# A change to a kernel

A Trainium2 kernel in Tile for eight cores. Each change is traced through the code before it is run; then its result is given, and at the end why.

## The inputs

From the reference program:

~~~python
kernel_name = 'mk_vit_tower_cls_d1_tok_img1024_r4_1e375f'
~~~

The reference program's inputs, by name, type and shape, before any split over the cores:

~~~text
x: bfloat16 [8, 512, 256, 4]
cls_tok: bfloat16 [1, 1, 256]
L0_tok_weight: bfloat16 [256, 4]
L0_tok_weighted_sum: bfloat16 [256, 256]
L0_attn_w_qkv: bfloat16 [768, 256]
L0_attn_b_qkv: bfloat16 [768]
L0_attn_w_out: bfloat16 [256, 256]
L0_attn_b_out: bfloat16 [256]
L0_ffn_W_router: bfloat16 [256, 8]
L0_ffn_W_gate: bfloat16 [8, 256, 512]
L0_ffn_b_gate: bfloat16 [8, 512]
L0_ffn_W_up: bfloat16 [8, 256, 512]
L0_ffn_b_up: bfloat16 [8, 512]
L0_ffn_W_out: bfloat16 [8, 512, 256]
L0_ffn_b_out: bfloat16 [8, 256]
~~~

## The kernel

This version passes the check below. Parts that the changes do not touch are left out, as marked.

~~~python
import numpy as np
import ml_dtypes
# ... lines 3 to 8 stand in the diff
ACT = mybir.ActivationFunctionType
OP = mybir.AluOpType
AX = mybir.AxisListType
NTOK = 513
NP = 528
NQ = 544
NG = 65
TT = 88
E = 8
HALVES = [(0, 257), (257, 271)]
NEWTON = 2
PIECES = [(0, 2), (2, 2), (4, 2)]
def input_shard_spec():
    return {"x": (("core_a", "core_b", "hbm"), None, None, None)}
def _consts():
    q = np.arange(128)
    ident = np.eye(128)
# ... lines 26 to 38 stand in the diff
        tc.tile_pool(name="ps", bufs=4, space=bass.MemoryType.PSUM) as ps,
    ):
        def pst(name, tag="m"):
            return ps.tile([128, 512], F32, name=name, tag=tag, bufs=4 if tag == "m" else 2)
        def psb(name, tag="m"):
            return ps.tile([128, 1024], BF, name=name, tag=tag, bufs=4 if tag == "m" else 2)
# ... lines 45 to 52 stand in the diff
                cc.wait_inc(sem, inc, acquire=[dst[:]])
        for i, (t0, nt) in enumerate(PIECES):
            for t in range(nt):
# ... lines 56 to 62 stand in the diff
        xin = ins["x"].rearrange("a (t p) i d -> p (a t) (i d)", p=128)
        cst = sb.tile([128, cnp.shape[1]], BF, name="cst")
        ws = sb.tile([128, 2, 256], BF, name="ws")
        wd = sb.tile([128, 2, 4], BF, name="wd")
        nc.sync.dma_start(out=wd[:], in_=ins["L0_tok_weight"].rearrange("(k p) d -> p k d", p=128))
        nc.scalar.dma_start(out=cst[:], in_=cdram[:, :])
        nc.sync.dma_start(out=ws[:], in_=ins["L0_tok_weighted_sum"].rearrange("(k p) i -> p k i", p=128))
        for t in range(2):
            pool.dma_start(out=xs[:, t, :], in_=xin[:, t, :])
        for t in range(2, 4):
            nc.sync.dma_start(out=xs[:, t, :], in_=xin[:, t, :])
        ident = cst[:, 0:128]
# ... lines 75 to 80 stand in the diff
        nc.sync.dma_start(out=wqkv[:], in_=ins["L0_attn_w_qkv"].rearrange("(k p) c -> p k c", p=128))
        wor = sb.tile([128, 2, 256], BF, name="wor")
        nc.sync.dma_start(out=wor[:], in_=ins["L0_attn_w_out"].rearrange("(k p) c -> p k c", p=128))
        bqkv = ins["L0_attn_b_qkv"]
        bq = sb.tile([8, 32], BF, name="bq")
        nc.sync.dma_start(out=bq[:], in_=bqkv[0:256].rearrange("(h c) -> h c", c=32))
# ... lines 87 to 89 left out
        nc.sync.dma_start(out=bo[:], in_=ins["L0_attn_b_out"].rearrange("(a c) -> a c", a=1))
        wr = sb.tile([128, 2, 8], BF, name="wr")
        nc.sync.dma_start(out=wr[:], in_=ins["L0_ffn_W_router"].rearrange("(k p) e -> p k e", p=128))
        bgu = sb.tile([64, 128], BF, name="bgu")
        nc.sync.dma_start(out=bgu[0:32, :], in_=ins["L0_ffn_b_gate"].rearrange("e (m p) -> (e m) p", p=128))
        nc.sync.dma_start(out=bgu[32:64, :], in_=ins["L0_ffn_b_up"].rearrange("e (m p) -> (e m) p", p=128))
        bout = sb.tile([8, 256], BF, name="bout")
        nc.sync.dma_start(out=bout[:], in_=ins["L0_ffn_b_out"][:, :])
# ... lines 98 to 103 stand in the diff
        warm = sb.tile([128, 512], BF, name="warm")
        dve.memset(warm[:], 0.0)
        wps = pst("warmps", "acc")
        for _ in range(8):
# ... lines 108 to 113 stand in the diff
        dve.memset(xT[:, :, 0:1], 0.0)
        dve.memset(xT[:, :, NTOK:NP], 0.0)
        hn = sb.tile([128, 2, NQ], BF, name="hn")
        dve.memset(hn[:, :, NP:NQ], 0.0)
        wo = sb.tile([128, 2, 512], BF, name="wo")
# ... lines 119 to 126 left out
        for d in range(4):
            dve.tensor_scalar(out=dg[:, 0, d, :], in0=ident, scalar1=wdf[:, 0, d:d + 1], scalar2=None, op0=OP.mult)
            act.mul(dg[:, 1, d, :], ident, wdf[:, 1, d:d + 1])
        wemb = sb.tile([128, 2, 4, 256], BF, name="wemb")
        for oc in range(2):
            for ic in range(2):
                p = pst("wembp")
                pe.matmul(p[:, :], lhsT=ws[:, oc, ic * 128:(ic + 1) * 128], rhs=dg[:, oc].rearrange("p d o -> p (d o)"), start=True, stop=True)
                eng = act.copy if ic == 0 else dve.tensor_copy
                eng(out=wemb[:, ic, :, oc * 128:(oc + 1) * 128], in_=p[:, :].rearrange("p (d o) -> p d o", d=4))
        h32 = sb.tile([128, 2, NP], F32, name="h32")
        h16 = sb.tile([128, 2, NP], BF, name="h16")
        for t in range(4):
            p = psb("xtp")
            xv = xs[:, t, :].rearrange("p (i d) -> p i d", d=4)
            for ic in range(2):
                for d in range(4):
                    k = ic * 4 + d
                    pe.transpose(p[:, k * 128:(k + 1) * 128], xv[:, ic * 128:(ic + 1) * 128, d], ident)
            eng = act.copy if t % 2 == 1 else dve.tensor_copy
            eng(out=xT[:, :, 1 + t * 128:1 + (t + 1) * 128], in_=p[:, :].rearrange("p (k n) -> p k n", k=8))
        def embed(c0, cn, oc):
            p = pst("hp")
            for k in range(8):
                pe.matmul(p[:, 0:cn], lhsT=wemb[:, k // 4, k % 4, oc * 128:(oc + 1) * 128], rhs=xT[:, k, c0:c0 + cn],
                          start=(k == 0), stop=(k == 7 and c0 > 0), skip_group_check=True)
            if c0 == 0:
                pe.matmul(p[:, 0:1], lhsT=clsr[0:1, oc * 128:(oc + 1) * 128], rhs=onerow[:, 0:1], start=False, stop=True, skip_group_check=True)
            act.copy(out=h16[:, oc, c0:c0 + cn], in_=p[:, 0:cn])
            dve.tensor_copy(out=h32[:, oc, c0:c0 + cn], in_=p[:, 0:cn])
        def ln_var(sq, nt, tag):
            var = pst("var", tag)
            for t in range(nt):
                for oc in range(2):
                    pe.matmul(var[0:TT, t:t + 1], lhsT=sq[:, oc, t * TT:(t + 1) * TT], rhs=ones[:, 0:1], start=(oc == 0), stop=(oc == 1), skip_group_check=True)
            return var
        def ln_rstd(var, nt, rs, y32=None):
            x_ = wk.tile([TT, 6], F32, name="lnx")[:, 0:nt]
            y_ = (wk.tile([TT, 6], F32, name="lny") if y32 is None else y32)[:, 0:nt]
            a_ = wk.tile([TT, 6], F32, name="lna")[:, 0:nt]
            dve.tensor_scalar(out=x_, in0=var[0:TT, 0:nt], scalar1=1e-5, scalar2=None, op0=OP.add)
            yield
            dve.tensor_scalar(out=a_.bitcast(I32), in0=x_.bitcast(I32), scalar1=1, scalar2=None, op0=OP.arith_shift_right)
            yield
            dve.tensor_scalar(out=y_.bitcast(I32), in0=a_.bitcast(I32), scalar1=-1.0, scalar2=float(0x5F3759DF), op0=OP.mult, op1=OP.add)
            yield
            for it in range(NEWTON):
                dve.tensor_tensor(out=a_, in0=y_, in1=y_, op=OP.mult)
                yield
                dve.scalar_tensor_tensor(out=a_, in0=a_, scalar=-0.5, in1=x_, op0=OP.mult, op1=OP.mult)
                yield
                if it == NEWTON - 1:
                    dve.scalar_tensor_tensor(out=rs[:, 0, 0:nt], in0=a_, scalar=1.5, in1=y_, op0=OP.add, op1=OP.mult)
                dve.scalar_tensor_tensor(out=y_, in0=a_, scalar=1.5, in1=y_, op0=OP.add, op1=OP.mult)
                yield
            dve.tensor_tensor(out=rs[:, 1, 0:nt], in0=y_, in1=rs[:, 0, 0:nt], op=OP.subtract)
            yield
        def ln_bcast(rs, t0, nt, tag):
            rb = pst("rb", tag)
            for t in range(nt):
                for k in range(2):
                    pe.matmul(rb[:, t * TT:(t + 1) * TT], lhsT=rs[:, k, t0 + t:t0 + t + 1].to_broadcast([TT, 128]), rhs=ident[0:TT, 0:TT], start=(k == 0), stop=(k == 1), skip_group_check=True)
            return rb[:, 0:nt * TT].unsqueeze(1).to_broadcast([128, 2, nt * TT])
        hc1 = sb.tile([128, 2, NP], F32, name="hc1", tag="hc")
        sq1 = sb.tile([128, 2, NP], BF, name="sq1", tag="sq")
        def mean1(c0, cn):
            mean = pst("mean", "t")
            for oc in range(2):
                pe.matmul(mean[:, 0:cn], lhsT=ones[:], rhs=h16[:, oc, c0:c0 + cn], start=(oc == 0), stop=(oc == 1))
            return mean
        def center1(mean, c0, cn):
            dve.tensor_tensor(out=hc1[:, :, c0:c0 + cn], in0=h32[:, :, c0:c0 + cn], in1=mean[:, 0:cn].unsqueeze(1).to_broadcast([128, 2, cn]), op=OP.subtract)
# ... lines 199 to 203 left out
        ma = mean1(*HALVES[0])
        center1(ma, *HALVES[0])
        embed(*HALVES[1], 1)
        square1(*HALVES[0])
        mb = mean1(*HALVES[1])
# ... lines 209 to 215 stand in the diff
            n = len(grp)
            p = psb("wop", tag)
            for j, (sid, off) in enumerate(grp):
                for oc in range(2):
                    pe.transpose(p[:, j * 256 + oc * 128:j * 256 + (oc + 1) * 128], wo[:, oc, off:off + 128], ident)
            eng(out=wsh[:, a:a + n, :], in_=p[:, 0:n * 256].rearrange("p (s c) -> p s c", s=n))
# ... lines 222 to 225 left out
        for kc in range(2):
            p = psb("wtp", "t")
            for k in range(6):
                pe.transpose(p[:, k * 128:(k + 1) * 128], wqkv[:, k, kc * 128:(kc + 1) * 128], ident)
            wtp.append(p)
        windows(0, act.copy, "acc")
        var1 = ln_var(sq1, 6, "acc")
        for kc, p in enumerate(wtp):
            act.copy(out=wqT[:, kc, :], in_=p[:, 0:256])
            for dup in range(2):
                act.copy(out=wkT[:, kc, :, dup, :], in_=p[:, 256:512].rearrange("c (g d) -> c g d", d=16))
            act.copy(out=wvT[:, kc].rearrange("c d g -> c g d"), in_=p[:, 512:768].rearrange("c (g d) -> c g d", d=16))
        rs1 = wk.tile([TT, 2, 6], BF, name="lnrs")
        lnc = ln_rstd(var1, 6, rs1)
        next(lnc)
        blkf = sb.tile([128, 8], F32, name="blkf")
        dve.tensor_copy(out=blkf[:], in_=blk)
        lq = sb.tile([8, 4, 32], BF, name="lq")
        dve.tensor_copy(out=lq[:], in_=bq[:].unsqueeze(1).to_broadcast([8, 4, 32]))
        next(lnc)
        lk = sb.tile([16, 8, 16], BF, name="lk")
        dve.tensor_copy(out=lk[:], in_=bkv[:, 0, :].unsqueeze(1).to_broadcast([16, 8, 16]))
        lvt = sb.tile([16, 16], BF, name="lvt")
        p = psb("lvp", "acc")
        pe.transpose(p[0:16, 0:16], bkv[:, 1, :], ident[0:16, 0:16])
        dve.tensor_copy(out=lvt[:], in_=p[0:16, 0:16])
        next(lnc)
        par16 = sb.tile([16, 2], F32, name="par16")
        dve.tensor_reduce(out=par16[:], in_=d16[0:16, :].rearrange("p (a t) -> p t a", t=2), axis=AX.X, op=OP.add)
        next(lnc)
        lv = sb.tile([16, 4, 2, 16], BF, name="lv")
        for d2 in range(2):
            dve.tensor_scalar(out=lv[:, :, d2, :], in0=lvt[:].unsqueeze(1).to_broadcast([16, 4, 16]), scalar1=par16[:, d2:d2 + 1], scalar2=None, op0=OP.mult)
            next(lnc)
        pair = sb.tile([16, 8], BF, name="pair")
        dve.tensor_tensor(out=pair[:], in0=d16[0:16, 0:16:2], in1=d16[0:16, 1:16:2], op=OP.add)
        next(lnc)
        bT = sb.tile([128, 32], F32, name="bT")
        p = pst("btp", "acc")
        pe.matmul(p[:, 0:8], lhsT=lq[:].rearrange("k a b -> k (a b)"), rhs=ident[0:8, 0:8], start=True, stop=True, skip_group_check=True)
        pe.matmul(p[:, 8:24], lhsT=lk[:].rearrange("k a b -> k (a b)"), rhs=ident[0:16, 0:16], start=True, stop=True, skip_group_check=True)
        pe.matmul(p[:, 24:32], lhsT=lv[:].rearrange("k a b c -> k (a b c)"), rhs=pair[:], start=True, stop=True, skip_group_check=True)
        dve.tensor_copy(out=bT[:], in_=p[:, 0:32])
        windows(4, act.copy, "t")
        for _ in lnc:
# ... lines 271 to 273 left out
        for oc in range(2):
            pe.matmul(p[:, oc:oc + 1], lhsT=bo[0:1, oc * 128:(oc + 1) * 128], rhs=onerow[:, 0:1], start=True, stop=True, skip_group_check=True)
        dve.tensor_copy(out=boT[:], in_=p[:, 0:2])
        bguT = sb.tile([128, 64], F32, name="bguT")
        p = psb("bgp", "acc")
        pe.transpose(p[:, 0:64], bgu[:, :], ident[0:64, 0:64])
        act.copy(out=bguT[:], in_=p[:, 0:64])
        nident = sb.tile([128, 128], BF, name="nident")
        act.mul(nident[:], ident, -1.0)
        for (t0, nt) in ((0, 3), (3, 3)):
            c0, cn = t0 * TT, nt * TT
            rbb = ln_bcast(rs1, t0, nt, "m")
            dve.tensor_tensor(out=hn[:, :, c0:c0 + cn], in0=hc1[:, :, c0:c0 + cn], in1=rbb, op=OP.mult)
        windows(8, act.copy)
        for oc in range(2):
# ... lines 289 to 323 left out
        def scores(j, half):
            t0, t1 = blocks[j]
# ... lines 326 to 328 left out
            for t in (range(t0, t0 + 3) if half == 0 else range(t0 + 3, t1)):
                for b in range(4):
                    for sp in range(2):
                        g = (2 * t + sp) * 4 + b
                        c = ((t - t0) * 4 + b) * 16
                        pe.matmul(s_[64 * sp:64 * sp + 64, c:c + 16], lhsT=qxv[:, g, :], rhs=kd[:, g, :], start=(t == t0 and b == 0), stop=False,
                                  skip_group_check=True, tile_position=(0, 64 * sp))
        def rowmax(j):
            m = st[j]["m"]
            mx = wk.tile([128, 24], BF, name="smx")
# ... lines 339 to 354 left out
        def transp(j):
# ... lines 356 to 359 left out
            pt = wk.tile([128, 6, 128], BF, name="ptile")
            act.copy(out=pt[:, 0:nb, :], in_=tp[:, 0:nb * 128].rearrange("p (t c) -> p t c", c=128))
            st[j]["pt"] = pt
        def attend(j):
            t0, t1 = blocks[j]
            pt = st[j]["pt"]
            ov = pst("ov", "acc")
            i0, i1 = 4 * t0, min(4 * t1, NG)
            for t in range(t0, t1):
                for k8 in range(8):
# ... lines 370 to 373 left out
                    pe.matmul(ov[64 * s:64 * s + 64, (i - i0) * 16:(i - i0 + 1) * 16], lhsT=vxv[:, kap, :], rhs=pt[:, t - t0, k8 * 16:(k8 + 1) * 16],
                              start=True, stop=True, skip_group_check=True, tile_position=(0, 64 * s))
# ... lines 376 to 381 left out
        def vxd(k):
            dve.tensor_scalar(out=vx[:, :, k, :], in0=vd[:], scalar1=blkf[:, k:k + 1], scalar2=None, op0=OP.mult)
# ... lines 384 to 410 left out
        transp(2)
        oall_copy(0)
        windows(16, dve.tensor_copy)
        oall_copy(1)
        windows(20, dve.tensor_copy)
# ... lines 416 to 426 stand in the diff
        for h in range(16):
            for par in range(2):
                s = (h + 8 * par) % 16
                base = 32 * h + (h + 8 * par) // 16
                jobs.append((h, par, s, base, 33 if par == 0 else 32))
# ... lines 432 to 440 stand in the diff
                for (h, par, sid, r0, nu) in jobs:
                    lo, hi = max(r0, c0), min(r0 + nu, c0 + cn)
                    if lo < hi:
                        a = par + 2 * (lo - r0)
                        n = hi - lo
                        pe.matmul(y[:, yo + lo - c0:yo + hi - c0], lhsT=wsh[:, wpos[sid], oc * 128:(oc + 1) * 128], rhs=oall[:, (h % 2) * 8 + h // 2, a:a + 2 * (n - 1) + 1:2],
                                  start=first, stop=False, skip_group_check=True)
                        first = False
# ... lines 449 to 664 stand in the diff
~~~

## The check

Each version is built for the chip and then run in the instruction-level simulator with its race detector on. The run must end, and the outputs must be finite and agree with the reference within bounds. A version can fail by a data race, a semaphore race, a deadlock, NaN or inf, wrong values, a read of memory that it has not written, or a refusal by the build. The simulator fills memory that was never written with NaN and refuses most reads of bytes that still belong to an earlier tile. Tile gives a tile its slot at its first write; tiles of one tag take their slots in the order in which the code first writes them, while other ready work may be reordered; a deadlock over slots is found when the kernel is built.

## Change 1, to the kernel above

~~~diff
--- before.py
+++ after.py
@@ -3,6 +3,8 @@
 import concourse.bass as bass
 from concourse import mybir
 BF = mybir.dt.bfloat16
+F16 = mybir.dt.float16
+U16 = mybir.dt.uint16
 F32 = mybir.dt.float32
 U32 = mybir.dt.uint32
 I32 = mybir.dt.int32
@@ -26,13 +28,26 @@
     blk = (q[:, None] // 16 == np.arange(8)[None, :]).astype(np.float64)
     iota8 = np.tile(np.arange(8)[None, :], (128, 1))
     d16 = (q[:, None] % 16 == np.arange(16)[None, :]).astype(np.float64)
-    return np.concatenate([ident, blk, iota8, d16], 1).astype(ml_dtypes.bfloat16)
+    tri = (q[:, None] < np.arange(TT)[None, :]).astype(np.float64)
+    i128 = np.tile(q[None, :], (128, 1))
+    i16 = np.tile(np.arange(16)[None, :], (128, 1))
+    ct = np.tile((np.arange(8)[:, None] - np.arange(8)[None, :] + 6).reshape(1, 64), (128, 1))
+    dec = np.tile(np.array([[0] + [-1] * 8]), (128, 1))
+    return np.concatenate([ident, blk, iota8, d16, tri, i128, i16, ct, dec, q[:, None]], 1).astype(ml_dtypes.bfloat16)
+def _consts16():
+    q = np.arange(128)
+    rep2 = 2.0 * (q[:, None] % 16 == q[None, :] % 16)
+    itok = np.tile(np.arange(NP)[None, :], (128, 1))
+    tok = q[:, None] + TT * np.arange(6)[None, :]
+    return np.concatenate([rep2, itok, tok], 1).astype(np.float16)
 def kernel(tc, ins, outs):
     nc = tc.nc
     out = outs[0]
     pe, dve, act, pool = nc.tensor, nc.vector, nc.scalar, nc.gpsimd
     cnp = _consts()
     cdram = nc.inline_tensor(cnp, name="consts_tbl")
+    cnp16 = _consts16()
+    cdram16 = nc.inline_tensor(cnp16, name="consts16_tbl")
     with (
         tc.tile_pool(name="sb", bufs=1) as sb,
         tc.tile_pool(name="wk", bufs=2) as wk,
@@ -45,8 +60,8 @@
         groups8 = [list(range(8))]
         mine = [sb.tile([TT, nt, 256], BF, name=f"mine{i}") for i, (t0, nt) in enumerate(PIECES)]
         with tc.manual_schedule():
-            _compute(tc, nc, ins, cnp, cdram, sb, wk, pst, psb, mine)
-        every = [sb.tile([TT, 8, nt * 256], BF, name=f"every{i}", tag=("u1", "u2", "eC")[i]) for i, (t0, nt) in enumerate(PIECES)]
+            _compute(tc, nc, ins, cnp, cdram, cnp16, cdram16, sb, wk, pst, psb, mine)
+        every = [sb.tile([TT, 8, nt * 256], BF, name=f"every{i}", tag=("u2", "u3", "eC")[i]) for i, (t0, nt) in enumerate(PIECES)]
         with tc.collective(replica_groups=groups8, shared_outs=[ev[:] for ev in every], sems=3) as cc:
             for sem, dst, src in zip(cc.sems, every, mine):
                 inc = cc.remote_dma_broadcast_einops(dst[:], src[:].rearrange("p t f -> p (t f)"), remote_sem=sem, repeat="R p f -> S p R f")
@@ -56,7 +71,7 @@
                 lo = (t0 + t) * TT
                 n = min(TT, NTOK - lo)
                 nc.sync.dma_start(out=out[:, lo:lo + n, :].rearrange("r p f -> p r f"), in_=every[i][0:n, :, t * 256:(t + 1) * 256])
-def _compute(tc, nc, ins, cnp, cdram, sb, wk, pst, psb, mine):
+def _compute(tc, nc, ins, cnp, cdram, cnp16, cdram16, sb, wk, pst, psb, mine):
     pe, dve, act, pool = nc.tensor, nc.vector, nc.scalar, nc.gpsimd
     if True:
         xs = sb.tile([128, 4, 1024], BF, name="xs", tag="u2")
@@ -75,6 +90,14 @@
         blk = cst[:, 128:136]
         iota8 = cst[:, 136:144]
         d16 = cst[:, 144:160]
+        co = 160
+        tri = cst[:, co:co + TT]
+        i128 = cst[:, co + TT:co + TT + 128]
+        co += TT + 128
+        i16 = cst[:, co:co + 16]
+        ctab = cst[:, co + 16:co + 80]
+        dec9 = cst[:, co + 80:co + 89]
+        iop = cst[:, co + 89:co + 90]
         clsr = sb.tile([1, 256], BF, name="clsr")
         nc.sync.dma_start(out=clsr[:], in_=ins["cls_tok"].rearrange("a b c -> (a b) c"))
         wqkv = sb.tile([128, 6, 256], BF, name="wqkv")
@@ -98,6 +121,14 @@
         wg = sb.tile([128, E, 2, 512], BF, name="wg")
         wu = sb.tile([128, E, 2, 512], BF, name="wu")
         wf = sb.tile([128, E, 4, 256], BF, name="wf")
+        c16 = sb.tile([128, cnp16.shape[1]], F16, name="c16")
+        nc.sync.dma_start(out=c16[:], in_=cdram16[:, :])
+        rep2 = c16[:, 0:128]
+        itok = c16[:, 128:128 + NP]
+        tokv = c16[:, 128 + NP:134 + NP]
+        bge = sb.tile([8, 8, 128], BF, name="bge")
+        nc.sync.dma_start(out=bge[:, 0:4, :].rearrange("e m p -> e (m p)"), in_=ins["L0_ffn_b_gate"][:, :])
+        nc.sync.dma_start(out=bge[:, 4:8, :].rearrange("e m p -> e (m p)"), in_=ins["L0_ffn_b_up"][:, :])
         for e0, e1 in ((0, 2), (2, 5), (5, 8)):
             for (w, nm) in ((wg, "W_gate"), (wu, "W_up"), (wf, "W_out")):
                 nc.sync.dma_start(out=w[:, e0:e1].rearrange("p e k m -> p (e k) m"), in_=ins["L0_ffn_" + nm][e0:e1].rearrange("e (k p) m -> p (e k) m", p=128))
@@ -108,6 +139,15 @@
             pe.matmul(wps[:, :], lhsT=warm[:, 0:128], rhs=warm[:, :], start=True, stop=True, skip_group_check=True)
         ones = sb.tile([128, 128], BF, name="ones")
         dve.memset(ones[:], 1.0 / 256.0)
+        nones = sb.tile([128, 128], BF, name="nones")
+        dve.memset(nones[:], -1.0 / 256.0)
+        onesb = sb.tile([TT, TT], BF, name="onesb")
+        dve.memset(onesb[:], 1.0)
+        hnp = sb.tile([128, 3 * NP, 2], BF, name="hnp")
+        pool.memset(hnp[:, 0:NP, :], 0.0)
+        pool.memset(hnp[:, 2 * NP:3 * NP, :], 0.0)
+        o9 = sb.tile([TT, 9], I32, name="o9")
+        pool.memset(o9[:], 0)
         onerow = sb.tile([1, 208], BF, name="onerow")
         dve.memset(onerow[:], 1.0)
         xT = sb.tile([128, 8, NP], BF, name="xT", tag="u3")
@@ -209,7 +249,7 @@
         center1(mb, *HALVES[1])
         square1(*HALVES[1])
         sets = [(s, 128 + 16 * s) for s in range(16)] + [(16 + s, 16 * s - 128) for s in range(9, 16)]
-        wsh = sb.tile([128, 23, 256], BF, name="wsh")
+        wsh = sb.tile([128, 23, 256], BF, name="wsh", tag="wsh")
         wpos = {sid: j for j, (sid, _) in enumerate(sets)}
         def windows(a, eng, tag="t"):
             grp = sets[a:a + 4]
@@ -416,11 +456,9 @@
         attend(2)
         oall_copy(2)
         dve.tensor_scalar(out=oall[:, :, 64], in0=oall[:, :, 64], scalar1=blkf[:, 0:1], scalar2=None, op0=OP.mult)
-        h1 = sb.tile([128, 2, NP], F32, name="h1")
         h1b = sb.tile([128, 2, NP], BF, name="h1b")
         hlo = sb.tile([128, 2, NP], BF, name="hlo")
         hhi = sb.tile([128, 2, NP], BF, name="hhi")
-        hn2 = sb.tile([128, 2, NP], BF, name="hn2")
         hc2 = sb.tile([128, 2, NP], F32, name="hc2", tag="hc")
         sq2 = sb.tile([128, 2, NP], BF, name="sq2", tag="sq")
         jobs = []
@@ -432,9 +470,12 @@
                 if s > 8:
                     jobs.append((h, par, 16 + s, base + 1, 32))
         rows = [(t0 * TT, nt * TT) for (t0, nt) in PIECES]
+        ys = [None] * 3
+        def yview(pi):
+            return ys[pi][:, :].rearrange("p (o n) -> p o n", o=2)[:, :, 0:rows[pi][1]]
         def outproj(pi):
             c0, cn = rows[pi]
-            y = pst("y")
+            y = ys[pi] = pst("y")
             first = True
             for oc in range(2):
                 yo = oc * 256
@@ -449,216 +490,332 @@
                     yield
                 if c0 + cn > NTOK:
                     pe.matmul(y[:, yo + NTOK - c0:yo + cn], lhsT=warm[0:8, 0:128], rhs=warm[0:8, 0:c0 + cn - NTOK], start=False, stop=False, skip_group_check=True)
-            yv = y[:, :].rearrange("p (o n) -> p o n", o=2)[:, :, 0:cn]
-            dve.tensor_tensor(out=h1b[:, :, c0:c0 + cn], in0=yv, in1=h32[:, :, c0:c0 + cn], op=OP.add)
-            dve.tensor_tensor(out=h1[:, :, c0:c0 + cn], in0=yv, in1=h32[:, :, c0:c0 + cn], op=OP.add)
+            dve.tensor_tensor(out=h1b[:, :, c0:c0 + cn], in0=yview(pi), in1=h32[:, :, c0:c0 + cn], op=OP.add)
         def mean2(pi):
             c0, cn = rows[pi]
-            mean = pst("mean", "t")
             for oc in range(2):
-                pe.matmul(mean[:, 0:cn], lhsT=ones[:], rhs=h1b[:, oc, c0:c0 + cn], start=(oc == 0), stop=(oc == 1))
-            return mean
-        def center2(mean, pi):
+                for kc in range(2):
+                    pe.matmul(ys[pi][:, oc * 256:oc * 256 + cn], lhsT=nones[:], rhs=h1b[:, kc, c0:c0 + cn], start=False, stop=(kc == 1), skip_group_check=True)
+        def center2(pi):
             c0, cn = rows[pi]
-            dve.tensor_tensor(out=hc2[:, :, c0:c0 + cn], in0=h1[:, :, c0:c0 + cn], in1=mean[:, 0:cn].unsqueeze(1).to_broadcast([128, 2, cn]), op=OP.subtract)
+            dve.tensor_tensor(out=hc2[:, :, c0:c0 + cn], in0=yview(pi), in1=h32[:, :, c0:c0 + cn], op=OP.add)
+            act.copy(out=hhi[:, :, c0:c0 + cn], in_=hc2[:, :, c0:c0 + cn])
             act.activation(sq2[:, :, c0:c0 + cn], hc2[:, :, c0:c0 + cn], ACT.Square)
-            act.copy(out=hhi[:, :, c0:c0 + cn], in_=hc2[:, :, c0:c0 + cn])
-            pool.tensor_tensor(out=hlo[:, :, c0:c0 + cn], in0=hc2[:, :, c0:c0 + cn], in1=hhi[:, :, c0:c0 + cn], op=OP.subtract)
+        def lowpart(pi):
+            c0, cn = rows[pi]
+            dve.tensor_tensor(out=hlo[:, :, c0:c0 + cn], in0=hc2[:, :, c0:c0 + cn], in1=hhi[:, :, c0:c0 + cn], op=OP.subtract)
+        NV = [TT] * 5 + [NTOK - 5 * TT]
+        mx = sb.tile([TT, 6, 8], F32, name="mx")
+        ix = sb.tile([TT, 6, 8], U32, name="ix")
+        oh = sb.tile([TT, 2, 6, 8], BF, name="oh")
+        ohm = sb.tile([TT, 2, 6, 8], F32, name="ohm")
+        rk = sb.tile([TT, 2, 6], I32, name="rk")
+        rlo = sb.tile([TT, 2, 6], I32, name="rlo")
+        rlf = sb.tile([TT, 2, 6], F32, name="rlf")
+        rhi = sb.tile([TT, 2, 6], I32, name="rhi")
+        w0 = sb.tile([TT, 2, 6], F32, name="w0")
+        asl = sb.tile([TT, 2, 6, 128], F16, name="asl")
+        zps = [None] * 3
+        def logits(pi):
+            p = zps[pi] = pst("lg", "t")
+            for j in range(2):
+                for k in range(4):
+                    t = 2 * pi + j
+                    pe.matmul(p[0:TT, j * 8:j * 8 + 8], lhsT=(hhi, hlo)[k // 2][:, k % 2, t * TT:(t + 1) * TT], rhs=wr[:, k % 2, :], start=(k == 0), stop=(k == 3), skip_group_check=True)
+        def front(pi):
+            p = zps[pi]
+            for j in range(2):
+                dve.max(out=mx[:, 2 * pi + j, :], in_=p[0:TT, j * 8:j * 8 + 8])
+            for j in range(2):
+                dve.max_index(out=ix[:, 2 * pi + j, :], in_max=mx[:, 2 * pi + j, :], in_values=p[0:TT, j * 8:j * 8 + 8])
+            j0 = 2 * pi
+            dve.tensor_tensor(out=oh[:, :, j0:j0 + 2, :], in0=iota8[0:TT, :].unsqueeze(1).unsqueeze(2).to_broadcast([TT, 2, 2, 8]),
+                              in1=ix[:, j0:j0 + 2, 0:2].rearrange("p j k -> p k j").unsqueeze(3).to_broadcast([TT, 2, 2, 8]), op=OP.is_equal)
+        cum = pst("cum", "acc")
+        cst0 = [True]
+        def cmm(o, lhsT, rhs):
+            pe.matmul(o, lhsT=lhsT, rhs=rhs, start=cst0[0], stop=False, skip_group_check=True)
+            cst0[0] = False
+        def cumsum(pi):
+            for j in (2 * pi, 2 * pi + 1):
+                v = NV[j]
+                for k in range(2):
+                    cmm(cum[0:TT, j * 8:j * 8 + 8], tri[0:v, :], oh[0:v, k, j, :])
+                    if j + 1 < 6:
+                        n = 2 * ((j + 2) // 2) - 1 - j if j % 2 == 0 else 0
+                        if n:
+                            cmm(cum[0:TT, (j + 1) * 8:(j + 2) * 8], onesb[0:v, :], oh[0:v, k, j, :])
+                    cmm(cum[0:TT, 64:72], onesb[0:v, :], oh[0:v, k, j, :])
+        def cumahead(pi):
+            j1 = 2 * pi + 2
+            n = 6 - j1
+            for j in (2 * pi, 2 * pi + 1):
+                for k in range(2):
+                    cmm(cum[0:TT, j1 * 8:48].rearrange("p (j e) -> p j e", e=8), onesb[:, :], oh[:, k, j:j + 1, :].to_broadcast([TT, n, 8]))
+        def rank(pi):
+            j0 = 2 * pi
+            js = slice(j0, j0 + 2)
+            cv = cum[0:TT, j0 * 8:j0 * 8 + 16].rearrange("p (j e) -> p j e", e=8).unsqueeze(1).to_broadcast([TT, 2, 2, 8])
+            tmp = wk.tile([TT, 2, 2, 8], F32, name="rtmp")
+            dve.tensor_tensor(out=tmp[:], in0=cv, in1=oh[:, :, js, :], op=OP.mult)
+            yield
+            dve.scalar_tensor_tensor(out=ohm[:, :, js, :], in0=cv, scalar=128.0, in1=oh[:, :, js, :], op0=OP.is_ge, op1=OP.mult)
+            yield
+            dve.tensor_reduce(out=rlf[:, :, js], in_=tmp[:], axis=AX.X, op=OP.add)
+            yield
+            dve.tensor_copy(out=rk[:, :, js], in_=rlf[:, :, js])
+            yield
+            dve.tensor_scalar(out=rlo[:, :, js], in0=rk[:, :, js], scalar1=127, scalar2=None, op0=OP.bitwise_and)
+            dve.tensor_scalar(out=rhi[:, :, js], in0=rk[:, :, js], scalar1=7, scalar2=None, op0=OP.arith_shift_right)
+            yield
+            dve.tensor_tensor(out=w0[:, :, js], in0=ix[:, js, 0:2].rearrange("p j k -> p k j"), in1=rhi[:, :, js], op=OP.add)
+            yield
+            for j in (j0, j0 + 1):
+                for k in range(2):
+                    dve.tensor_scalar(out=asl[:, k, j, :], in0=i128[0:TT, :], scalar1=rlo[:, k, j:j + 1], scalar2=None, op0=OP.is_equal)
+                yield
+        bt = sb.tile([TT, 2, 6, 16], F16, name="bt")
+        btk = sb.tile([TT, 2, 6, 16], F16, name="btk")
+        btw = sb.tile([TT, 2, 6, 16], F16, name="btw")
+        e9 = sb.tile([TT, 9], F32, name="e9")
+        xs_ = sb.tile([128, 16], F32, name="xslot")
+        wsl = sb.tile([128, 16], F32, name="wslot")
+        idx = sb.tile([128, 16, 8], U16, name="idx")
+        eti = sb.tile([TT, 8], I32, name="eti")
+        oht = sb.tile([8, 8], BF, name="oht")
+        biasd = sb.tile([128, 8, 8], F32, name="biasd")
+        hga = sb.tile([128, 16, 128, 2], BF, name="hga", tag="eC")
+        hg = [hga[:, t] for t in range(16)]
+        def slotsum(b):
+            p = pst("xsl")
+            n = 0
+            for j in range(6):
+                for k in range(2):
+                    pe.matmul(p[:, 0:16], lhsT=asl[0:NV[j], k, j, :], rhs=b[0:NV[j], k, j, :], start=(n == 0), stop=(n == 11), skip_group_check=True)
+                    n += 1
+            return p
+        def slots():
+            yi = wk.tile([TT, 8], I32, name="yi")
+            dve.tensor_scalar(out=yi[:], in0=cum[0:TT, 64:72], scalar1=-1.0, scalar2=0.0, op0=OP.add, op1=OP.max)
+            yield
+            dve.tensor_scalar(out=o9[:, 1:9], in0=yi[:], scalar1=7, scalar2=None, op0=OP.arith_shift_right)
+            yield
+            dve.tensor_tensor_scan(out=e9[:], data0=dec9[0:TT, :], data1=o9[:], initial=7.0, op0=OP.add, op1=OP.add)
+            yield
+            tmp = wk.tile([TT, 2, 6, 8], F32, name="stmp")
+            dve.tensor_tensor(out=tmp[:].rearrange("p k j e -> p (k j) e"), in0=ohm[:].rearrange("p k j e -> p (k j) e"), in1=e9[:, 0:8].unsqueeze(1).to_broadcast([TT, 12, 8]), op=OP.mult)
+            yield
+            ts = wk.tile([TT, 2, 6], F32, name="ts")
+            dve.tensor_reduce(out=ts[:], in_=tmp[:], axis=AX.X, op=OP.add)
+            yield
+            dve.tensor_tensor(out=ts[:], in0=ts[:], in1=w0[:], op=OP.add)
+            yield
+            dve.tensor_tensor(out=bt[:].rearrange("p k j s -> p (k j) s"), in0=i16[0:TT, :].unsqueeze(1).to_broadcast([TT, 12, 16]), in1=ts[:].rearrange("p k j -> p (k j)").unsqueeze(2).to_broadcast([TT, 12, 16]), op=OP.is_equal)
+            yield
+            dve.tensor_tensor(out=btk[:], in0=bt[:], in1=tokv[0:TT, :].unsqueeze(1).unsqueeze(3).to_broadcast([TT, 2, 6, 16]), op=OP.mult)
+            yield
+            p = slotsum(btk)
+            xb = wk.tile([128, 16, 8], F16, name="xb")
+            dve.tensor_tensor(out=xb[:], in0=p[:, 0:16].unsqueeze(2).to_broadcast([128, 16, 8]), in1=blk.unsqueeze(1).to_broadcast([128, 16, 8]), op=OP.mult)
+            dve.tensor_copy(out=xs_[:], in_=p[:, 0:16])
+            yield
+            p = pst("idxp", "t")
+            pe.matmul(p[:, 0:128], lhsT=rep2, rhs=xb[:].rearrange("p t g -> p (t g)"), start=True, stop=True, skip_group_check=True)
+            dve.tensor_scalar(out=idx[:].rearrange("p t g -> p (t g)"), in0=p[:, 0:128], scalar1=float(2 * NP), scalar2=None, op0=OP.add)
+            yield
+        def gather(t):
+            pool.indirect_copy(hg[t], hnp[:], idx[:, t, :], i_know_this_is_slow=True)
+        def experts():
+            cmpt = wk.tile([TT, 8, 8], F32, name="cmpt")
+            dve.tensor_tensor(out=cmpt[:], in0=e9[:, 1:9].unsqueeze(1).to_broadcast([TT, 8, 8]), in1=ctab[0:TT, :].rearrange("p (t e) -> p t e", e=8), op=OP.is_le)
+            yield
+            et = wk.tile([TT, 8], F32, name="et")
+            dve.tensor_reduce(out=et[:], in_=cmpt[:], axis=AX.X, op=OP.add)
+            yield
+            dve.tensor_scalar(out=eti[:], in0=et[:], scalar1=7.0, scalar2=None, op0=OP.min)
+            dve.tensor_scalar(out=oht[:], in0=et[0:8, :], scalar1=7.0, scalar2=iopf[0:8, :], op0=OP.min, op1=OP.is_equal)
+            yield
+            p = pst("bdp", "t")
+            for g in range(8):
+                pe.matmul(p[:, g * 8:(g + 1) * 8], lhsT=bge[:, g, :], rhs=oht[:], start=True, stop=True, skip_group_check=True)
+            dve.tensor_copy(out=biasd[:].rearrange("p g t -> p (g t)"), in_=p[:, 0:64])
+            yield
+        ewT = sb.tile([8, NP], BF, name="ewT")
+        ow = sb.tile([TT, 2, 6, 8], BF, name="ow")
+        def weights(y32):
+            nt = 6
+            ex = wk.tile([TT, 6, 8], F32, name="ex")
+            dve.tensor_tensor(out=ex[:], in0=mx[:], in1=mx[:, :, 0:1].to_broadcast([TT, nt, 8]), op=OP.subtract)
+            yield
+            dve.tensor_tensor(out=ex[:], in0=ex[:], in1=y32[:].unsqueeze(2).to_broadcast([TT, nt, 8]), op=OP.mult)
+            th = wk.tile([TT, 6, 8], F32, name="th")
+            act.activation(th[:], ex[:], ACT.Tanh, scale=0.5)
+            yield
+            dn = wk.tile([TT, 6, 8], F32, name="dn")
+            dve.tensor_scalar(out=dn[:], in0=th[:], scalar1=-0.5, scalar2=0.5, op0=OP.mult, op1=OP.add)
+            yield
+            dve.reciprocal(out=dn[:], in_=dn[:])
+            yield
+            dve.tensor_scalar(out=ex[:], in0=dn[:], scalar1=-1.0, scalar2=None, op0=OP.add)
+            yield
+            z = wk.tile([TT, 6], F32, name="z")
+            dve.tensor_reduce(out=z[:], in_=ex[:], axis=AX.X, op=OP.add)
+            yield
+            den = wk.tile([TT, 6], F32, name="den")
+            dve.scalar_tensor_tensor(out=den[:], in0=z[:], scalar=1e-8, in1=dn[:, :, 1], op0=OP.mult, op1=OP.add)
+            yield
+            dve.reciprocal(out=den[:], in_=den[:])
+            yield
+            w12 = wk.tile([TT, 2, 6], F32, name="w12")
+            dve.tensor_tensor(out=w12[:], in0=ex[:, :, 0:2].rearrange("p j k -> p k j"), in1=den[:].unsqueeze(1).to_broadcast([TT, 2, 6]), op=OP.mult)
+            yield
+            dve.tensor_tensor(out=btw[:], in0=bt[:], in1=w12[:].unsqueeze(3).to_broadcast([TT, 2, 6, 16]), op=OP.mult)
+            yield
+            dve.tensor_tensor(out=ow[:], in0=oh[:], in1=w12[:].unsqueeze(3).to_broadcast([TT, 2, 6, 8]), op=OP.mult)
+            yield
+            p = slotsum(btw)
+            dve.tensor_copy(out=wsl[:], in_=p[:, 0:16])
+            yield
+            for pi in range(3):
+                c0, cn = rows[pi]
+                p = pst("ewtp", "t")
+                for j in range(2):
+                    for k in range(2):
+                        pe.matmul(p[0:8, j * TT:(j + 1) * TT], lhsT=ow[:, k, 2 * pi + j, :], rhs=ident[0:TT, 0:TT], start=(k == 0), stop=(k == 1), skip_group_check=True)
+                act.copy(out=ewT[:, c0:c0 + cn], in_=p[0:8, 0:cn])
+                yield
         def ln2_hn(rs, pi):
             c0, cn = rows[pi]
             rbb = ln_bcast(rs, 2 * pi, 2, "t")
-            yield
-            dve.tensor_tensor(out=hn2[:, :, c0:c0 + cn], in0=hc2[:, :, c0:c0 + cn], in1=rbb, op=OP.mult)
-            yield
-        ewT = sb.tile([8, NP], BF, name="ewT")
-        ewb = sb.tile([128, E, NP], BF, name="ewb", tag="u3")
-        def logits():
-            p = pst("lg", "t")
-            for j in range(6):
-                for k in range(4):
-                    pe.matmul(p[0:TT, j * 8:j * 8 + 8], lhsT=(hhi, hlo)[k // 2][:, k % 2, j * TT:(j + 1) * TT], rhs=wr[:, k % 2, :], start=(k == 0), stop=(k == 3), skip_group_check=True)
-            return p[0:TT, 0:48].rearrange("p (t e) -> p t e", e=8)
-        ohw = []
-        def routing(lgp, y32):
-            nt = 6
-            lg = wk.tile([TT, 6, 8], F32, name="lg")[:, 0:nt, :]
-            dve.tensor_tensor(out=lg, in0=lgp, in1=y32[:].unsqueeze(2).to_broadcast([TT, 6, 8]), op=OP.mult)
-            yield
-            mx = wk.tile([TT, 6, 8], F32, name="mx")[:, 0:nt, :]
-            ix = wk.tile([TT, 6, 8], U32, name="ix")[:, 0:nt, :]
-            for j in range(nt):
-                dve.max(out=mx[:, j, :], in_=lg[:, j, :])
-            yield
-            ex = wk.tile([TT, 6, 8], F32, name="ex")[:, 0:nt, :]
-            dve.tensor_tensor(out=ex, in0=mx, in1=mx[:, :, 0:1].to_broadcast([TT, nt, 8]), op=OP.subtract)
-            th = wk.tile([TT, 6, 8], F32, name="th")[:, 0:nt, :]
-            act.activation(th, ex, ACT.Tanh, scale=0.5)
-            for j in range(nt):
-                dve.max_index(out=ix[:, j, :], in_max=mx[:, j, :], in_values=lg[:, j, :])
-            yield
-            ixf = wk.tile([TT, 6, 2], F32, name="ixf")[:, 0:nt, :]
-            dve.tensor_copy(out=ixf, in_=ix[:, :, 0:2])
-            dn = wk.tile([TT, 6, 8], F32, name="dn")[:, 0:nt, :]
-            dve.tensor_scalar(out=dn, in0=th, scalar1=-0.5, scalar2=0.5, op0=OP.mult, op1=OP.add)
-            yield
-            dve.reciprocal(out=dn, in_=dn)
-            io = iota8[0:TT, :].unsqueeze(1).to_broadcast([TT, nt, 8])
-            ohs = []
-            for k in range(2):
-                oh = wk.tile([TT, 6, 8], F32, name=f"oh{k}")[:, 0:nt, :]
-                dve.tensor_tensor(out=oh, in0=io, in1=ixf[:, :, k:k + 1].to_broadcast([TT, nt, 8]), op=OP.is_equal)
-                ohs.append(oh)
-            yield
-            dve.tensor_scalar(out=ex, in0=dn, scalar1=-1.0, scalar2=None, op0=OP.add)
-            yield
-            z = wk.tile([TT, 6], F32, name="z")[:, 0:nt]
-            dve.tensor_reduce(out=z, in_=ex, axis=AX.X, op=OP.add)
-            yield
-            den = wk.tile([TT, 6], F32, name="den")[:, 0:nt]
-            dve.scalar_tensor_tensor(out=den, in0=z, scalar=1e-8, in1=dn[:, :, 1], op0=OP.mult, op1=OP.add)
-            yield
-            dve.reciprocal(out=den, in_=den)
-            yield
-            w12 = wk.tile([TT, 6, 2], F32, name="w12")[:, 0:nt, :]
-            dve.tensor_tensor(out=w12, in0=ex[:, :, 0:2], in1=den.unsqueeze(2).to_broadcast([TT, nt, 2]), op=OP.mult)
-            yield
-            for k in range(2):
-                ow = sb.tile([TT, 6, 8], BF, name=f"ow{k}")
-                dve.tensor_tensor(out=ow[:], in0=ohs[k], in1=w12[:, :, k:k + 1].to_broadcast([TT, nt, 8]), op=OP.mult)
-                ohw.append(ow)
-            yield
-        def ew_transpose(pi):
-            c0, cn = rows[pi]
-            p = pst("ewtp", "t")
-            for j in range(2):
-                for k in range(2):
-                    pe.matmul(p[0:8, j * TT:(j + 1) * TT], lhsT=ohw[k][:, 2 * pi + j, :], rhs=ident[0:TT, 0:TT], start=(k == 0), stop=(k == 1), skip_group_check=True)
-            dve.tensor_copy(out=ewT[:, c0:c0 + cn], in_=p[0:8, 0:cn])
-        def ewbcast(e, c0, cn):
-            p = pst("ewbp", "t")
-            for j in range(2):
-                pe.matmul(p[:, j * 256:j * 256 + cn], lhsT=ident[0:8, e + j:e + j + 1].to_broadcast([8, 128]), rhs=ewT[:, c0:c0 + cn], start=True, stop=True, skip_group_check=True)
-            act.copy(out=ewb[:, e:e + 2, c0:c0 + cn], in_=p[:, :].rearrange("p (j n) -> p j n", j=2)[:, :, 0:cn])
+            dve.tensor_tensor(out=hnp[:, NP + c0:NP + c0 + cn, :].rearrange("p n k -> p k n"), in0=hc2[:, :, c0:c0 + cn], in1=rbb, op=OP.mult)
+            yield
         def run(g, n=None):
             k = 0
             for _ in g:
                 k += 1
                 if n is not None and k >= n:
                     return
+        def zip_run(*gs):
+            gs = list(gs)
+            while gs:
+                for g in list(gs):
+                    try:
+                        next(g)
+                    except StopIteration:
+                        gs.remove(g)
+        dummy = []
+        def warmup(n):
+            if not dummy:
+                dummy.append(pst("warmps"))
+            for _ in range(n):
+                pe.matmul(dummy[0][:, :], lhsT=warm[:, 0:128], rhs=warm[:, :], start=True, stop=True, skip_group_check=True)
+        iopf = sb.tile([128, 1], F32, name="iopf")
+        pool.tensor_copy(out=iopf[:], in_=iop)
         run(outproj(0))
         g1 = outproj(1)
-        run(g1, 47)
-        mean = mean2(0)
-        center2(mean, 0)
+        run(g1, 30)
+        mean2(0)
+        center2(0)
         run(g1)
         g2 = outproj(2)
-        run(g2, 47)
-        mean = mean2(1)
-        center2(mean, 1)
+        lowpart(0)
+        run(g2, 30)
+        mean2(1)
+        logits(0)
+        center2(1)
+        front(0)
         run(g2)
-        mean = mean2(2)
-        center2(mean, 2)
+        cumsum(0)
+        cumahead(0)
+        lowpart(1)
+        mean2(2)
+        logits(1)
+        center2(2)
+        front(1)
+        warmup(1)
+        cumsum(1)
+        cumahead(1)
+        lowpart(2)
+        run(rank(0))
+        logits(2)
         var = ln_var(sq2, 6, "acc")
-        lgp = logits()
-        wps2 = pst("warmps", "acc")
-        for _ in range(4):
-            pe.matmul(wps2[:, :], lhsT=warm[:, 0:128], rhs=warm[:, :], start=True, stop=True, skip_group_check=True)
+        front(2)
+        warmup(1)
+        cumsum(2)
         rs2 = wk.tile([TT, 2, 6], BF, name="lnrs")
         y32 = wk.tile([TT, 6], F32, name="y32")
-        run(ln_rstd(var, 6, rs2, y32))
-        run(ln2_hn(rs2, 0))
-        def background():
-            rt = routing(lgp, y32)
-            next(rt)
-            yield
-            next(rt)
-            yield
-            yield from ln2_hn(rs2, 1)
-            yield from rt
+        warmup(2)
+        def norm2():
+            yield from ln_rstd(var, 6, rs2, y32)
             for pi in range(3):
-                for _ in range((8, 2, 2)[pi]):
-                    yield
-                if pi == 1:
-                    yield from ln2_hn(rs2, 2)
-                ew_transpose(pi)
-                yield
-        groups = [(pi, e, mc) for pi in range(3) for e in range(E) for mc in range(4)]
-        accs = {}
-        pend = []
-        tasks = [background()]
-        def step(n):
-            for _ in range(n):
-                while tasks:
-                    try:
-                        next(tasks[0])
-                        break
-                    except StopIteration:
-                        tasks.pop(0)
-        def finish_piece(pi):
-            t0, nt = PIECES[pi]
+                yield from ln2_hn(rs2, pi)
+        nrm = norm2()
+        run(rank(1), 5)
+        zip_run(rank(2), slots(), nrm)
+        for t in range(16):
+            gather(t)
+        warmup(6)
+        zip_run(experts(), weights(y32))
+        _, regs = nc.values_load_multi_w_load_instructions(eti[0:1, 0:8], engines=[mybir.EngineType.PE], min_val=0, max_val=7,
+                                                           skip_runtime_bounds_check_because="the expert index is a count of eight comparisons, clamped to 7")
+        eoa = sb.tile([128, 16, 256], BF, name="eoa", tag="wsh")
+        sma = sb.tile([128, 16, NP], BF, name="sma", tag="u1")
+        eo = [eoa[:, t, :] for t in range(16)]
+        sm = [sma[:, t, :] for t in range(16)]
+        hus = {}
+        sgs = {}
+        def wsel(w, t, a, sl):
+            if t < 8:
+                return w[:, t, a, sl]
+            return w[:, bass.ds(regs[t - 8], 1), a, sl].rearrange("p a b -> p (a b)")
+        def bias(t, g):
+            if t < 8:
+                c = (g // 4) * 32 + t * 4 + g % 4
+                return bguT[:, c:c + 1]
+            return biasd[:, g, t - 8:t - 7]
+        def gates(t):
+            p = pst("pg")
+            for mc in range(4):
+                for kc in range(2):
+                    pe.matmul(p[:, mc * 128:(mc + 1) * 128], lhsT=wsel(wg, t, kc, slice(mc * 128, (mc + 1) * 128)), rhs=hg[t][:, :, kc], start=(kc == 0), stop=(kc == 1), skip_group_check=True)
+            sg = sgs[t] = wk.tile([128, 4, 128], BF, name="sg", bufs=3)
+            for mc in range(4):
+                act.activation(sg[:, mc, :], p[:, mc * 128:(mc + 1) * 128], ACT.Silu, bias=bias(t, mc))
+        def ups(t):
+            p = pst("pu")
+            for mc in range(4):
+                for kc in range(2):
+                    pe.matmul(p[:, mc * 128:(mc + 1) * 128], lhsT=wsel(wu, t, kc, slice(mc * 128, (mc + 1) * 128)), rhs=hg[t][:, :, kc], start=(kc == 0), stop=(kc == 1), skip_group_check=True)
+            hu = hus[t] = wk.tile([128, 4, 128], BF, name="hu", bufs=3)
+            for mc in range(4):
+                dve.scalar_tensor_tensor(out=hu[:, mc, :], in0=p[:, mc * 128:(mc + 1) * 128], scalar=bias(t, 4 + mc), in1=sgs[t][:, mc, :], op0=OP.add, op1=OP.mult)
+        def down(t):
+            p = pst("eop", "acc")
+            for mc in range(4):
+                pe.matmul(p[:, 0:256], lhsT=hus[t][:, mc, :], rhs=wsel(wf, t, mc, slice(0, 256)), start=(mc == 0), stop=(mc == 3), skip_group_check=True)
+            act.copy(out=eo[t], in_=p[:, 0:256])
+        def spread(t):
+            dve.tensor_scalar(out=sm[t], in0=itok, scalar1=xs_[:, t:t + 1], scalar2=wsl[:, t:t + 1], op0=OP.is_equal, op1=OP.mult)
+        for t in range(16):
+            gates(t)
+            if t >= 2:
+                down(t - 2)
+            ups(t)
+            spread(t)
+        down(14)
+        down(15)
+        for pi, (t0, nt) in enumerate(PIECES):
             c0, cn = rows[pi]
+            acc = pst("acc", "m")
+            for dc in range(2):
+                pe.matmul(acc[:, dc * 256:dc * 256 + cn], lhsT=bout[:, dc * 128:(dc + 1) * 128], rhs=ewT[:, c0:c0 + cn], start=(dc == 0), stop=False, skip_group_check=True)
+            for t in range(16):
+                for dc in range(2):
+                    pe.matmul(acc[:, dc * 256:dc * 256 + cn], lhsT=eo[t][:, dc * 128:(dc + 1) * 128], rhs=sm[t][:, c0:c0 + cn], start=False, stop=(t == 15), skip_group_check=True)
             fo = wk.tile([128, 2, 176], BF, name="fo")
-            dve.tensor_tensor(out=fo[:, :, 0:cn], in0=accs[pi][:, :].rearrange("p (o n) -> p o n", o=2)[:, :, 0:cn], in1=h1[:, :, c0:c0 + cn], op=OP.add)
-            yield
+            dve.tensor_tensor(out=fo[:, :, 0:cn], in0=acc[:, :].rearrange("p (o n) -> p o n", o=2)[:, :, 0:cn], in1=h1b[:, :, c0:c0 + cn], op=OP.add)
             p = psb("fot", "t")
             for j in range(nt):
                 for dc in range(2):
                     pe.transpose(p[0:TT, j * 256 + dc * 128:j * 256 + (dc + 1) * 128], fo[:, dc, j * TT:(j + 1) * TT], ident)
             act.copy(out=mine[pi][:], in_=p[0:TT, 0:nt * 256].rearrange("p (t c) -> p t c", t=nt))
-            yield
-        ready = []
-        def scale():
-            pi, e, mc, hu = pend.pop(0)
-            c0, cn = rows[pi]
-            ht = wk.tile([128, 176], BF, name="ht", bufs=6)
-            (pool if pi == 0 and mc % 2 else dve).tensor_tensor(out=ht[:, 0:cn], in0=hu[:, 0:cn], in1=ewb[:, e, c0:c0 + cn], op=OP.mult)
-            ready.append((pi, e, mc, ht))
-        def drain():
-            pi, e, mc, ht = ready.pop(0)
-            c0, cn = rows[pi]
-            if e == 0 and mc == 0:
-                accs[pi] = pst("acc", "acc")
-                for dc in range(2):
-                    pe.matmul(accs[pi][:, dc * 256:dc * 256 + cn], lhsT=bout[:, dc * 128:(dc + 1) * 128], rhs=ewT[:, c0:c0 + cn], start=(dc == 0), stop=False, skip_group_check=True)
-            last = e == E - 1 and mc == 3
-            for dc in range(2):
-                pe.matmul(accs[pi][:, dc * 256:dc * 256 + cn], lhsT=wf[:, e, mc, dc * 128:(dc + 1) * 128], rhs=ht[:, 0:cn], start=False, stop=last, skip_group_check=True)
-            if mc == 0 and e % 2 == 0 and e + 2 < E:
-                ewbcast(e + 2, c0, cn)
-            if mc == 1 and e == E - 1 and pi < 2:
-                ewbcast(0, *rows[pi + 1])
-            if last:
-                tasks.append(finish_piece(pi))
-        LAG = 14
-        for gi, (pi, e, mc) in enumerate(groups):
-            c0, cn = rows[pi]
-            pg = pst("pgu")
-            for wi, w in enumerate((wg, wu)):
-                for kc in range(2):
-                    pe.matmul(pg[:, wi * 256:wi * 256 + cn], lhsT=w[:, e, kc, mc * 128:(mc + 1) * 128], rhs=hn2[:, kc, c0:c0 + cn], start=(kc == 0), stop=(kc == 1), skip_group_check=True)
-            sg = wk.tile([128, 176], BF, name="sg", bufs=3)
-            col = e * 4 + mc
-            act.activation(sg[:, 0:cn], pg[:, 0:cn], ACT.Silu, bias=bguT[:, col:col + 1])
-            while len(ready) > 1:
-                drain()
-            lag = LAG if gi < 60 else max(3, LAG - (gi - 60) // 2)
-            while len(pend) >= lag:
-                scale()
-            step(1)
-            hu = wk.tile([128, 176], BF, name="hu", bufs=LAG + 4)
-            if pi == 0 and gi % 2 == 1:
-                ub = wk.tile([128, 176], BF, name="ub")
-                act.activation(ub[:, 0:cn], pg[:, 256:256 + cn], ACT.Identity, bias=bguT[:, 32 + col:33 + col])
-                dve.tensor_tensor(out=hu[:, 0:cn], in0=ub[:, 0:cn], in1=sg[:, 0:cn], op=OP.mult)
-            else:
-                dve.scalar_tensor_tensor(out=hu[:, 0:cn], in0=pg[:, 256:256 + cn], scalar=bguT[:, 32 + col:33 + col], in1=sg[:, 0:cn], op0=OP.add, op1=OP.mult)
-            pend.append((pi, e, mc, hu))
-            step(1)
-            if gi == LAG - 2:
-                ewbcast(0, *rows[0])
-        while pend or ready:
-            while ready:
-                drain()
-            if pend:
-                scale()
-        step(100)
~~~

### Trace

1. The hunks, in order.
   - Imports: names for F16 and U16.
   - Constants: `cst` grows from 160 to 466 columns (tri, i128, i16, ctab, dec9, iop). A new fp16 table holds rep2, itok and tok.
   - `every` moves from tags u1, u2, eC to u2, u3, eC.
   - Loads: `c16` and `bge`.
   - Memsets: `nones`, `onesb`, the two outer thirds of `hnp`, and `o9`.
   - `wsh` gets a tag, later shared with `eoa`.
   - `h1` and `hn2` go. `outproj` keeps its PSUM tile in `ys`, and `mean2` accumulates the negated mean into it.
   - New: `front`, `cumsum`, `cumahead`, `rank`, `slots`, `gather`, `experts`, `weights`; `logits` now takes a piece.
   - The dense expert loop is replaced by 16 slot tiles of 128 rows. Tiles 8 to 15 select weights by PE registers. Tags u1 (`sma`), eC (`hga`) and wsh (`eoa`) are reused.

2. Constant columns. After tri and i128, `co` is 160+88+128 = 376. Then i16 is 376:392, ctab 392:456, dec9 456:465, iop 465:466, which matches the concatenation order. The values stay below 256, so they are exact in bf16. In the fp16 table the largest token value is 127+440 = 567, exact in fp16. This closes.

3. Does `every` on u2 and u3 receive remote data too early? The broadcast runs inside `tc.collective(... shared_outs=...)`, and a collective has ready signals from its peers. `sma` on u1 is read by the last accumulations, which agrees with `every` moving off u1. `hga` on eC is last read by `ups(15)`, before the final pieces. Other u1 and u2 users stand in left-out lines, so a space total cannot be formed.

4. Does accumulating the mean into `y` keep the sum? `y` is written with `start=first`, once per bank. The later writes, including the `warm` zeros for tokens 513 to 527, set the bits on both column groups. `mean2` uses `start=False`, so by the PSUM rules of the Trainium skill it adds where the bit is set. It adds -1/256 times the channel sum of `h1b`, and `center2` then adds `h32`. The result is the centred residual. This closes at `start=False, stop=(kc == 1)`.

5. Are the cumulative counts complete? For tile 0, tri gives strict predecessors and the even branch has n = 2*1-1-0 = 1, so tile 0 reaches tile 1. `cumahead(0)` carries tiles 0 and 1 into columns 16:48 for tiles 2 to 5. `cumahead(1)` carries tiles 2 and 3 into 32:48. Tile 4 reaches tile 5 by the even branch. NV[5] = 513-440 = 73 drops the padding. Only the first matmul has start, and all outputs cover partitions 0 to 87, so no second clear occurs. The counts hold.

6. Slot arithmetic. For expert e, `e9[e]` is 7-e plus the overflow tiles of the experts before it. An assignment with rank at least 128 goes to e + rhi + `e9[e]`, which is 8 or more; otherwise it goes to tile e. With 1026 assignments over 8 experts, overflow is at most floor((1026-8)/128) = 7 tiles, so tiles 0 to 14 suffice. `ctab` gives t-e+6 against `e9[e+1]` = 6-e plus the running overflow, so the count of true comparisons is the expert of overflow tile t. This closes.

7. PSUM tags. `cum` holds one acc slot until `slots` reads columns 64:72. `var` takes the other and is released by `ln_rstd`. `lg` tiles on tag t are each consumed by `front` before the next but one. `warmps` holds one of four m slots, while the three `y` tiles end at `center2`. No wait cycle appears in the write order.

8. Who writes `w0` and `asl`? Only `rank(pi)` does, for tiles 2*pi and 2*pi+1. Its yields are:
   - 1 after `tmp`;
   - 2 after `ohm`;
   - 3 after `rlf`;
   - 4 after `rk`;
   - 5 after `rlo` and `rhi`;
   - 6 after `w0[:, :, js]`;
   - 7 and 8 after each tile's `asl`.

   `run(rank(0))` goes to the end, and `rank(2)` is exhausted in `zip_run`.

9. What does `run(rank(1), 5)` execute? `run` counts `k += 1` and returns at `if n is not None and k >= n`. At the fifth yield k is 5 and it returns. The generator was created in the call and has no name, unlike `g1` and `g2`, which are named and resumed by `run(g1)` and `run(g2)`. Is it resumed by another line? The next line is `zip_run(rank(2), slots(), nrm)`, which holds no `rank(1)`. Hence the instructions after yield 5 are never emitted: `w0[:, :, 2:4]` and `asl[:, :, 2:4, :]` have no writer at all.

10. Are those bytes read? `slots` issues `dve.tensor_tensor(out=ts[:], in0=ts[:], in1=w0[:], op=OP.add)`, which takes all six tiles of `w0`, including 2 and 3. `slotsum` then loads `asl[0:NV[j], k, j, :]` for j = 2 and 3 as lhsT. Both tiles have names of their own in the one-buffer pool with no shared tag, and no memset touches either. The bytes are therefore unwritten and hold NaN.

11. Where would the NaN go? `ts` becomes NaN for tiles 2 and 3. If the comparison yields 0 there, `btk` is 0 for those rows, but `asl` is still NaN as the stationary operand and NaN times 0 is NaN. The slot sum is then NaN in every column, and `idx` and `xs_` are lost. A finite result is not possible, whichever read is refused first.

12. Does interleaving rescue it, or is there an earlier failure? `zip_run` advances `rank(2)`, `slots` and `nrm` one yield each. `slots` reads `ohm[:]` at its fourth turn, and `rank(2)` has written its `ohm` part by its second. `w0` of tiles 4 and 5 comes at turn 6 with `rank(2)` first, and `slots` reads `w0` also on turn 6, after it. The last `asl` is at turn 8, and `slotsum` runs on turn 9. So `rank(2)` is in time and only `rank(1)` is short.

13. The rest, briefly. The biases for t < 8 use (g//4)*32 + t*4 + g%4, which matches `bguT`. Empty slots give token 0 with weight 0. The gather index is 2*NP + 2*token. The Trainium skill does not say how the indirect copy counts its index, so that point stays open. The register select reads `eti`, clamped to 7.

14. Weighing. The unwritten `w0` and `asl` for tiles 2 and 3 are certain on every schedule, and their read precedes the gather, the register loads and the experts. The open gather point comes later. The expected first failure is the read of `w0` bytes that no instruction wrote, with NaN in the slot sums as the alternative form.

Verdict before the run: it reads memory that it has not written, or goes out of bounds (chance of passing: 3 in 100).

### Result

The version read memory that it had not written, or went out of bounds.

~~~text
concourse.bass_interp.WorkerFailure: Worker process crashed during simulation: 1 (exit code 1), 2 (exit code 1), 3 (exit code 1), 4 (exit code 1), 5 (exit code 1), 6 (exit code 1), 7 (exit code 1), 8 (exit code 1)
Worker 1 raised RuntimeError: Attempt to read data for sbuf tensor w0_1136 (id: 97) accessed memory that's partially uninitialized
(The other workers' errors are in this exception's `raised`, and on stderr.)
~~~

## Trying a fix

Step 9 found this fault: the message's `w0_1136` is the tile `w0`, partially unwritten because `run(rank(1), 5)` abandons its generator. A repair must emit the rest of `rank(1)`, also covering `asl`, before `slots` reads. Naming and resuming it keeps the intended interleaving.

~~~diff
--- before.py
+++ after.py
@@ -751,6 +751,7 @@
                 yield from ln2_hn(rs2, pi)
         nrm = norm2()
-        run(rank(1), 5)
-        zip_run(rank(2), slots(), nrm)
+        rk1 = rank(1)
+        run(rk1, 5)
+        zip_run(rk1, rank(2), slots(), nrm)
         for t in range(16):
             gather(t)
~~~

The resumed generator writes `w0[:, :, 2:4]` on its first turn and finishes `asl` on its third, while `slots` reads them on turns 6 and 9, so every tile is then written. No tile or PSUM slot is added. The remaining risk is code that the fault hid: the index unit of `indirect_copy`, the register selects of the weights, and the reused tags. The index arithmetic fits an element count, so passing is more likely than not. Chance of passing: 77 in 100.

The patched version passed the check.

The run confirms that resuming `rk1` supplies the missing writes and that nothing behind them fails the check; the patched version was not run on a chip. The patch cures the fault and undoes no part of the change. It keeps the partial run and the interleaving. The register selects and reused tags that the forecast feared passed as they stand. No other printed generator is left unfinished.

## Why change 1 failed

What decides is a rule of Python generators, read from the code: instructions after a `yield` are emitted only if something advances the generator past it, and a generator to which no name, list or other object keeps a reference cannot be advanced again. `run` drops its reference when it returns, and nothing else holds this one. Before the change there were no slot tiles; the routing ran through `background()`, held in `tasks`, whose `yield from rt` emitted its remainder.

A chip would be harmed too (not run): no instruction writes those `w0` and `asl` bytes, so leftover SBUF contents enter the matmul that makes the slot sums and hence the gather indices. The exact values are not determined.

The trace in hindsight. Steps 8 to 10 decided it, and they hold: they count the yields, find that nothing resumes the unnamed generator, and name the reader.

Step 6 is false where it says "overflow is at most floor((1026-8)/128) = 7 tiles, so tiles 0 to 14 suffice". Only non-empty experts lose one; two experts with 513 assignments each give 512>>7 = 4 each, so 8 overflow tiles and tiles 0 to 15. The code has 16, so the closing stands.

Step 7 ends `cum` too early: `slots` reads columns 64:72 on its first turn, and `rank(2)` reads `cum` again for `ohm` on its second. No acc tile is first written in between, so the conclusion stands.

The patched version's pass bears out the slot order of step 7 and, for the simulator only, the gather index left open in step 13. Its build settles the space total that step 3 left open. The run showed no second fault.

To carry over. When a generator that emits instructions is run for a fixed number of yields, count which writes lie past that yield and check that something still holds the generator, by a name or in a list, and resumes it far enough to emit those writes before the first reader of those bytes.
